# A change to a kernel

A Trainium2 kernel in raw Bass. Each change is traced through the code before it is run; then its result is given, and at the end why.

## The inputs

From the reference program:

~~~python
kernel_name = 'mk_prb_d1_jaxref_r4_a6d52a'
~~~

The reference program's inputs, by name, type and shape:

~~~text
L0_attn_x: float32 [1, 4096, 256]
L0_attn_Wq: float32 [256, 256]
L0_attn_bq: float32 [256]
L0_attn_Wk: float32 [256, 256]
L0_attn_bk: float32 [256]
L0_attn_Wv: float32 [256, 256]
L0_attn_bv: float32 [256]
L0_attn_Wo: float32 [256, 256]
L0_attn_bo: float32 [256]
L0_attn_gamma: float32 [256]
L0_attn_beta: float32 [256]
L0_attn_W1: float32 [256, 1024]
L0_attn_b1: float32 [1024]
L0_attn_W2: float32 [1024, 256]
L0_attn_b2: float32 [256]
L0_ffn_gate_w: float32 [8, 256]
L0_ffn_gate_b: float32 [8]
L0_ffn_up_w: float32 [8, 816, 256]
L0_ffn_up_b: float32 [8, 816]
L0_ffn_gp_w: float32 [8, 816, 256]
L0_ffn_gp_b: float32 [8, 816]
L0_ffn_down_w: float32 [8, 256, 816]
L0_ffn_down_b: float32 [8, 256]
~~~

## The kernel

This version passes the check below. Parts that the changes do not touch are left out, as marked.

~~~python
import concourse.bass as bass
from concourse import mybir
from collections import namedtuple
from contextlib import ExitStack
import numpy as np
F32, F32R = mybir.dt.float32, mybir.dt.float32r
I32, U32 = mybir.dt.int32, mybir.dt.uint32
ALU, ACT, AX = mybir.AluOpType, mybir.ActivationFunctionType, mybir.AxisListType
ds = bass.ds
P = 128
S, D, H, DH, WIN = 4096, 256, 8, 32, 64
KC = D // P
F1 = 4 * D
FC1 = F1 // P
E, F = 8, 816
NT = S // P
GT = 4
FILLS = 6
GN = GT * P
NG = S // GN
# ... lines 21 to 25 left out
BT = 2 * P
NF = 2 * S // BT
NS = (2 * S + E * (P - 1)) // P - 2 * NF
NB = NF + NS
SLOTS = NF * BT + NS * P
REC = D + 2
FCH = 7
FR = F - (FCH - 1) * P
# ... lines 34 to 36 left out
DWW = FCH * D
ROWS_AT = 4
DV = 4
GA = 3
# ... lines 41 to 44 left out
C_ID, C_TRI, C_ONE, C_REV, C_TOK, C_BLK = 0, P, 2 * P, 3 * P, 3 * P + E, 3 * P + E + NT
C_EPS = C_BLK + NB
# ... lines 47 to 73 left out
SEGMENTS = dict(lead=LEAD, first=FIRST, mid=TURN, last=LAST, tail=TAIL)
assert all(len(uses) % 2 == 0 for uses in SEGMENTS.values())
Turn = namedtuple("Turn", "seg g f")
LEADING, OPENING, CLOSING, TRAILING = Turn("lead", 0, 0), Turn("first", 0, 0), Turn("last", NG - 1, NG - 2), Turn("tail", NG, NG - 1)
def uses_before(turn, count):
# ... lines 79 to 83 left out
    if turn.seg == "tail":
        return lead + opening + (NG - 2) * middle + count(LAST)
# ... lines 86 to 94 left out
def turned_rows(turn, n):
    return 1 - n, t_count(1 - n, turn.g * GT + GT, 1 if turn.seg == "last" else 2, turn)
# ... lines 97 to 102 left out
def program(nc, x, wq, wk, wv, wo, w1, w2, gate, rows, cols, gu_rec, dw_rec, bi_rec, const, out):
    xt_dram = nc.dram_tensor("xt_dram", (KC, P, PADROWS), F32, kind="Internal").ap().rearrange("k p s -> p k s")
    xs_dram = nc.dram_tensor("xs_dram", (SLOTS, REC), F32, kind="Internal").ap()
    with ExitStack() as ctx:
        def sems(names):
            return [ctx.enter_context(nc.semaphore(n)) for n in names.split()]
        def phase():
            stack = ExitStack()
            def tile(name, shape, dtype=F32):
                return stack.enter_context(nc.sbuf_tensor(name, [P, *shape] if isinstance(shape, list) else shape, dtype))
# ... lines 113 to 118 left out
        ident, eps = cst[:, C_ID:C_ID + P], cst[:, C_EPS:C_EPS + 1]
        xn = tile("xn", [NT, D])
        blk_e = tile("blk_e", (1, 2 * NB), I32)
# ... lines 122 to 159 left out
        rb, fold = tile("rb", [NB, E]), tile("fold", [NT, E])
        rbs, new = tile("rbs", [NB]), tile("new", [NB])
# ... lines 162 to 176 left out
        third, tile = phase()
        raw_gu = tile("raw_gu", [2, GUW])
        xr = tile("xr", [2, 2, REC])
        raw_dw = tile("raw_dw", [2, DWW])
        bias = tile("bias", [2, BIW])
# ... lines 182 to 188 stand in the diff
        kept, dest = tile("kept", [4], U32), tile("dest", [4], U32)
        kept_w, wgt = tile("kept_w", [2, 2]), tile("wgt", [2, 2])
        third.close()
        const_loaded, small_loaded, zrec_ready, xs_filled, pads_filled = sems("const_loaded small_loaded zrec_ready xs_filled pads_filled")
        late_loaded, sd_warm, xw_zero, first_hi = sems("late_loaded sd_warm xw_zero first_hi")
        wraw_loaded = sems("wraw_loaded_0 wraw_loaded_1 wraw_loaded_2 wraw_loaded_3 wraw_loaded_4")
        wraw_hi, wraw_split = sems("wraw_hi wraw_split")
        xg_loaded = sems(" ".join(f"xg_loaded_{g}" for g in range(NG)))
        xt_stored = sems("xt_stored_0 xt_stored_1 xt_stored_2 xt_stored_3")
        stats6, stats_ready, sd_ready, rstd_ready, shift_ready, xn_ready = sems("stats6 stats_ready sd_ready rstd_ready shift_ready xn_ready")
        xt_full, gate_zero, gate_full, lt_copied, logits_full = sems("xt_full gate_zero gate_full lt_copied logits_full")
        xt_copied = sems("xt_copied_0 xt_copied_1")
        route, route_exp, weights_ready, slots_ready, counts_kept, rank_ready, jump_ready, slot_step = sems("route route_exp weights_ready slots_ready counts_kept rank_ready jump_ready slot_step")
        staged, = sems("staged")
        scattered = sems("scattered_0 scattered_1")
        win_loaded, xw_hi, xw_split, xres_loaded = sems("win_loaded xw_hi xw_split xres_loaded")
        m_full, m_free = sems("m_full_0 m_full_1"), sems("m_free_0 m_free_1")
        m_hi, = sems("m_hi")
        s_full, masked = sems("s_full masked")
        t_full, t_free = sems("t_full_0 t_full_1"), sems("t_free_0 t_free_1")
        k_kept, v_kept = sems("k_kept v_kept")
        nbq_ready, probs_ready, share_kept, share_ready = sems("nbq_ready probs_ready share_kept share_ready")
        bo_ready, xb_ready, ln6, ln_stats, ln_sd, ln_rstd, scaled, x2_ready, x2_half, x2_summed = sems(
            "bo_ready xb_ready ln6 ln_stats ln_sd ln_rstd scaled x2_ready x2_half x2_summed")
# ... lines 213 to 218 stand in the diff
        y_sent = sems("y_sent_0 y_sent_1")
        out_stored, = sems("out_stored")
        x_g = x.rearrange("(g t p) d -> g p t d", t=GT, p=P)
        out_g = out.rearrange("(g t p) d -> g p t d", t=GT, p=P)
        DENSE = [(wq, wq_s, KC, D), (wk, wk_s, KC, D), (wv, wv_s, KC, D), (w1, w1_s, KC, F1), (w2, w2_s, FC1, D)]
        passed = dict(zip((mybir.EngineType.SP, mybir.EngineType.Pool, mybir.EngineType.DVE), sems("passed_sp passed_pool passed_dve")))
# ... lines 225 to 230 left out
        def wait_first_done(eng):
            for stored in xt_stored:
                eng.wait_ge(stored, 16 * (NG // GH))
# ... lines 234 to 249 left out
        def ring(c):
            return c % 3 if c < FCH - 1 else 3
        def before(b, c):
            n = FCH * b + (c - 2 if 3 <= c < FCH - 1 else c - 3 if c < 3 else 0)
            return None if isinstance(b, int) and n <= 0 else n
        def settle(eng):
            eng.sem_inc(passed[eng.engine])
        def through(b, p, n):
            return (b - p) * (n // 2) + n
        def blocks_of(eng, body):
            body(0, 0)
            body(1, 1)
            with eng.Fori(0, (NF - 4) // 2) as i:
                body(i * 2 + 2, 0)
                body(i * 2 + 3, 1)
            for b in range(NF - 2, NB):
                body(b, b % 2)
        def tiles_of(b):
            return 1 if isinstance(b, int) and b >= NF else 2
        def sent_by(b, p):
            return 16 * sum(tiles_of(n) for n in range(p, b, 2))
        def gu_cols(c):
            return slice(c * GUC, (c + 1) * GUC if c < FCH - 1 else GUW)
        def turns_of(eng, turn):
            turn(OPENING)
            with eng.Fori(0, NG - 2) as f:
# ... lines 276 to 279 left out
        def _(sp):
# ... lines 281 to 292 left out
            def fill_pad():
                sp.wait_ge(zrec_ready, 2)
                sp.dma_start(xt_dram[:, :, WIN + S:PADROWS], zrec[:, 0:KC * WIN].rearrange("p (k s) -> p k s", k=KC)).then_inc(pads_filled, 16)
            def store_xt(g):
                wait_copied(sp, g + 1)
                sp.dma_start(xt_dram[:, :, WIN + g * GN:WIN + (g + 1) * GN], xt[:, g % GH]).then_inc(xt_stored[g % GH], 16)
            def fill(n):
                tiles = SLOTS // P
                first, last = n * tiles // FILLS, (n + 1) * tiles // FILLS
                sp.dma_start(xs_dram.rearrange("(n p) c -> p n c", p=P)[:, first:last, :],
                             across(zrec[:, :], [P, last - first, REC])).then_inc(xs_filled, 16)
# ... lines 304 to 314 left out
            for g in range(GH, NG):
# ... lines 316 to 322 left out
            for g in range(GH + 1, NG):
# ... lines 324 to 330 left out
            def load_record(dst, records, b, loaded):
                e = sp.value_load(blk_e[0:1, ds(b, 1)], min_val=0, max_val=E - 1)
                new = sp.value_load(blk_e[0:1, ds(b + NB, 1)], min_val=0, max_val=1)
# ... lines 334 to 339 left out
            def load_rows_of(b, p, wait=True):
# ... lines 341 to 345 left out
                if tiles_of(b) == 2:
                    sp.dma_start(xr[:, p], xs_dram[ds(b * BT, BT), :].rearrange("(t p) c -> p t c", p=P)).then_inc(xr_loaded[p], 16)
                else:
                    sp.dma_start(xr[:, p, 0], xs_dram[ds((b + NF) * P, P), :]).then_inc(xr_loaded[p], 16)
            def load_dw(b, p, wait=True):
                if wait:
                    sp.wait_ge(dw_split, (b - 1) * DV)
                    settle(sp)
                    sp.wait_ge(dw_split_pool, (b - 1) * (FCH - DV))
                settle(sp)
                e = sp.value_load(blk_e[0:1, ds(b, 1)], min_val=0, max_val=E - 1)
                new = sp.value_load(blk_e[0:1, ds(b + NB, 1)], min_val=0, max_val=1)
                whole, tail = slice(0, DWW - D), slice(DWW - D, DWW)
                for at, of, cs in ((slice(0, P), slice(0, P), whole), (slice(0, WIN), slice(0, WIN), tail), (slice(WIN, P), slice(0, WIN), tail)):
                    sp.dma_start(raw_dw[at, p, cs], dw_rec[ds(e, 1), of, cs].rearrange("o p w -> p (o w)"), cond=new).then_inc(dw_loaded[p], 16)
            def load_bias(b, p, wait=True):
# ... lines 362 to 364 left out
                load_record(bias[:, p], bi_rec, b, bi_loaded[p])
# ... lines 366 to 373 left out
            with sp.Fori(0, NG - 3) as f:
# ... lines 375 to 378 left out
            turn(Turn("mid", NG - 2, NG - 3))
            b, n = late_value(Turn("mid", NG - 2, NG - 3), GT)
# ... lines 381 to 386 left out
            sp.wait_ge(m_full[b], n + 1)
            for k in range(2):
                sp.wait_ge(scattered[k], 16 * NT)
            sp.wait_ge(xs_filled, 16 * FILLS)
            for b in range(2):
# ... lines 392 to 400 stand in the diff
            load_gu(2, 0)
            load_rows_of(2, 0)
            load_bias(2, 0)
            def load_block(b, p):
                load_gu(b, p)
                load_dw(b - 1, 1 - p)
                load_rows_of(b, p)
                load_bias(b, p)
            with sp.Fori(0, (NF - 4) // 2) as i:
                load_block(i * 2 + 3, 1)
                load_block(i * 2 + 4, 0)
            for b in range(NF - 1, NB):
                load_block(b, b % 2)
            load_dw(NB - 1, (NB - 1) % 2)
            for p in range(2):
                sp.wait_ge(y_sent[p], sent_by(NB, p))
            sp.wait_ge(out_stored, 16 * NG)
        @block.gpsimd
        def _(pool):
# ... lines 420 to 431 left out
            def split_window(g, cs):
                pool.wait_ge(win_loaded, g * 16)
                settle(pool)
                nc.gpsimd.tensor_copy(xw_h[:, :, cs], xwin[:, :, cs]).then_inc(xw_hi, 1)
                pool.wait_ge(xw_hi, g + 1)
                nc.gpsimd.tensor_tensor(xw_l[:, :, cs], xwin[:, :, cs], xw_h[:, :, cs].bitcast(F32), ALU.subtract).then_inc(xw_split, 1)
            def split_first_window():
                pool.wait_ge(zrec_ready, 2)
                for part in (xw_h, xw_l):
                    nc.gpsimd.tensor_copy(part[:, :, 0:WIN], zrec[:, 0:KC * WIN].rearrange("p (k s) -> p k s", k=KC)).then_inc(xw_zero, 1)
                for g, to, of in ((0, slice(WIN, WIN + GN), slice(0, GN)), (1, slice(WIN + GN, WN), slice(0, WIN))):
# ... lines 443 to 446 left out
                    for k in range(KC):
                        ins = nc.gpsimd.tensor_tensor(xw_l[:, k, to], xt[:, g, k, of], xw_h[:, k, to].bitcast(F32), ALU.subtract)
# ... lines 449 to 451 left out
            def split_dense(n):
# ... lines 453 to 456 left out
                pieces = [slice(at, at + GN) for at in range(0, chunks * width, GN)]
                for cs in pieces:
                    ins = nc.gpsimd.tensor_copy(hi[:, cs], w[:, cs])
                ins.then_inc(wraw_hi, 1)
                pool.wait_ge(wraw_hi, n + 1)
                for cs in pieces:
                    ins = nc.gpsimd.tensor_tensor(lo[:, cs], w[:, cs], hi[:, cs].bitcast(F32), ALU.subtract)
# ... lines 464 to 484 left out
            split_window(1, slice(WIN, WN))
# ... lines 486 to 498 left out
            follow(nc.gpsimd.tensor_tensor(rt[11][:, :, :], src[:, :, :], rt[5][:, :, :], ALU.subtract))
# ... lines 500 to 524 left out
            def residual(g):
                pool.wait_ge(xres_loaded, g * 16 + 16)
                for j in range(GT):
# ... lines 528 to 530 left out
                    nc.gpsimd.tensor_tensor(xres[:, j, :], xres[:, j, :], b2_b, ALU.add).then_inc(x2_summed, 1)
            pool.wait_ge(xs_filled, 16 * FILLS)
            pool.wait_ge(weights_ready, 1)
            with pool.Fori(0, NG - 2) as g:
# ... lines 535 to 540 left out
                split_window(g + 2, slice(WIN, WN))
                settle(pool)
            scatter(NG - 2)
            residual(NG - 2)
            add_bias(NG - 1)
            scatter(NG - 1)
            residual(NG - 1)
            wait_dense_done(pool)
            def keep_meta(b, p):
                pool.wait_ge(xr_loaded[p], through(b, p, 16))
                settle(pool)
                n = tiles_of(b)
                nc.gpsimd.tensor_copy(kept[:, 2 * p:2 * p + n], xr[:, p, 0:n, D].bitcast(U32)).then_inc(y_kept, 1)
                nc.gpsimd.tensor_copy(kept_w[:, p, 0:n], xr[:, p, 0:n, D + 1]).then_inc(y_kept, 1)
            def use_meta(b, p):
                pool.wait_ge(y_kept, b * 2 + 2)
                settle(pool)
                if not isinstance(b, int) or b >= 2:
                    pool.wait_ge(y_sent[p], sent_by(b, p) if isinstance(b, int) else (b - p) * 16)
                    settle(pool)
                n = tiles_of(b)
                nc.gpsimd.tensor_copy(dest[:, 2 * p:2 * p + n], kept[:, 2 * p:2 * p + n]).then_inc(meta_ready, 1)
                nc.gpsimd.tensor_copy(wgt[:, p, 0:n], kept_w[:, p, 0:n]).then_inc(meta_ready, 1)
            def dw_low(b, p, c):
# ... lines 565 to 571 stand in the diff
                    pool.wait_ge(h_split, b * FCH + c)
                    settle(pool)
                pool.wait_ge(hhi_ready, b * FCH + (c + 1))
                n = tiles_of(b) * P
                low = ht[0:m, p, 1, c, 0:n] if c < FCH - 1 else ht[WIN:WIN + m, p, 0, c, 0:n]
                nc.gpsimd.tensor_tensor(low, hf[0:m, ring(c), 0:n], ht[0:m, p, 0, c, 0:n].bitcast(F32), ALU.subtract).then_inc(h_split, 1)
                if c == FCH - 1:
                    pool.wait_ge(h_split, b * FCH + FCH)
            def send(b, p):
                pool.wait_ge(y_ready, b + 1)
                if not isinstance(b, int) or b >= 1:
                    settle(pool)
                    pool.wait_ge(y_sent[1 - p], sent_by(b, 1 - p) if isinstance(b, int) else (b + p) * 16)
                settle(pool)
                for t in range(tiles_of(b)):
                    index = dest[:, 2 * p + t:2 * p + t + 1]
# ... lines 588 to 594 stand in the diff
                        dw_low(b - 1, 1 - p, DV + c)
                    if c == 2:
# ... lines 597 to 605 stand in the diff
                    send(b - 2, p)
            for b in range(3):
                body(b, b % 2)
# ... lines 609 to 619 stand in the diff
                act.wait_ge(stats_ready, g * GT + GT)
                nc.scalar.activation(sd[:, g % 2], mv[:, g % 2, :, 1], ACT.Sqrt, bias=eps).then_inc(sd_ready, 1)
            def normalise_group(g):
                act.wait_ge(shift_ready, g + 1)
                for t in range(GT):
                    nc.scalar.activation(xn[:, g * GT + t, :], rows_in(g)[:, t, :], ACT.Identity, bias=shift[:, g % 2, t:t + 1],
                                         scale=rstd[:, g % 2, t:t + 1]).then_inc(xn_ready, 1)
            def copy_group(g):
# ... lines 628 to 632 left out
                nc.scalar.activation(xt[:, g % GH, 0, :], bank[2 * (g % 2)][:, :], ACT.Copy).then_inc(xt_copied[0], 1)
            def copy_logits(h):
                act.wait_ge(gate_full, h + 1)
                nc.scalar.activation(lt[:, h, :], bank[4 + h][:, :], ACT.Copy).then_inc(lt_copied, 1)
# ... lines 637 to 644 left out
            def v_copy(at, j):
                b, n = m_use(f"V{j}", at)
                bk = full(f"V{j}", at)
                nc.scalar.activation(v[:, j, :, :], bk[:, 0:D].rearrange("p (h d) -> p h d", d=DH), ACT.Copy).then_inc(m_free[b], 1)
            def v_late(at, j):
                b, n = late_value(at, j)
                act.wait_ge(t_full[b], n)
                nc.scalar.activation(v[:, j, :, :], t_bank[b][:, 0:D].rearrange("p (h d) -> p h d", d=DH), ACT.Copy).then_inc(t_free[b], 1)
            def v_front(at):
                b, n = m_use("V1", at)
                act.wait_ge(m_full[b], n + 1)
                nc.scalar.activation(v[:, 0, :, :], v[:, GT, :, :], ACT.Copy).then_inc(v_kept, 1)
# ... lines 657 to 663 left out
            def pt_copy(at, j, r):
                act.wait_ge(t_full[r % 2], t_count(r % 2, at.g * GT + j, r // 2 + 1, at))
                nc.scalar.activation(pt[:, r].rearrange("p a n -> p (a n)"), t_bank[r % 2][:, :], ACT.Copy).then_inc(t_free[r % 2], 1)
            def shares_copy(at, j):
                act.wait_ge(t_full[0], t_count(0, at.g * GT + j, 3, at))
                nc.scalar.activation(shares[:, j % 2, :], t_bank[0][:, 0:D], ACT.Copy).then_inc(t_free[0], 1)
            def x2_hi(at):
                for n in range(2):
                    b, uses = turned_rows(at, n)
                    act.wait_ge(t_full[b], uses)
                    nc.scalar.activation(x2t_h[:, :, n * BT:(n + 1) * BT], t_bank[b][:, :].rearrange("p (k c) -> p k c", k=KC), ACT.Copy).then_inc(m_hi, 1)
            def gelu(at):
                for c in range(FC1):
# ... lines 677 to 682 left out
                    nc.scalar.activation(h_h[:, c, :], h1[:, c % 2, :], ACT.Copy).then_inc(gelu_hi, 1)
# ... lines 684 to 688 left out
            for g in range(NG):
                if 1 <= g < NG - 1:
# ... lines 691 to 696 left out
                if g == GH + 1:
# ... lines 698 to 700 left out
                    nc.scalar.activation(nbq[:, :], col[:, 0:KC], ACT.Copy, scale=-SCALE).then_inc(nbq_ready, 1)
# ... lines 702 to 704 left out
            copy_group(NG - 1)
            act.wait_ge(rstd_ready, NG)
# ... lines 707 to 714 left out
            def turn(at):
                g, more = at.g, at.seg != "last"
                for j in range(GT):
# ... lines 718 to 721 left out
                    elif j < GT - 1:
                        probs(at, j + 1, 0)
                    elif more:
                        v_copy(at, 2)
                    pt_copy(at, j, 2)
                    if more and j == 2:
# ... lines 728 to 731 left out
                    if more and j == 2:
# ... lines 733 to 739 left out
                    if more and j == 2:
                        v_front(at)
                        v_copy(at, 1)
                    elif more and j == GT - 1:
# ... lines 744 to 750 left out
                if more:
# ... lines 752 to 754 left out
                nc.scalar.activation(sd2[:, :], mv2[:, :, 1], ACT.Sqrt, bias=eps).then_inc(ln_sd, 1)
# ... lines 756 to 758 left out
            def rows_hi(b, p):
                act.wait_ge(ct_full, b + 1)
                n = tiles_of(b) * P
                nc.scalar.activation(xt_h[:, p, :, 0:n], bank[4][:, :].rearrange("p (k c) -> p k c", k=KC)[:, :, 0:n], ACT.Copy).then_inc(ct_hi, 1)
            def gate_bias(b, p, c):
                act.wait_ge(gu_full, b * FCH + (c + 1))
                n = tiles_of(b) * P
                if c < FCH - 1:
                    nc.scalar.activation(gs[:, ring(c), 0:n], bank[ring(c)][:, 0:n], ACT.Identity, bias=bias[:, p, c:c + 1]).then_inc(gs_ready, 1)
                else:
                    nc.scalar.activation(gs[WIN:WIN + FR, 3, 0:n], bank[3][0:FR, 0:n], ACT.Identity, bias=bias[0:FR, p, c:c + 1]).then_inc(gs_ready, 1)
            def silu(b, p, c):
                m = P if c < FCH - 1 else FR
                act.wait_ge(z_ready, b * FCH + (c + 1))
                n = tiles_of(b) * P
                nc.scalar.activation(hf[0:m, ring(c), 0:n], hf[0:m, ring(c), 0:n], ACT.Silu).then_inc(hf_ready, 1)
                if c == 0 and (not isinstance(b, int) or b >= 2):
                    act.wait_ge(y_full, b - 1)
                act.wait_ge(hf_ready, b * FCH + (c + 1))
                nc.scalar.activation(ht[0:m, p, 0, c, 0:n], hf[0:m, ring(c), 0:n], ACT.Copy).then_inc(hhi_ready, 1)
            def gu_high(b, p, c):
                if c == FCH - GA:
                    act.wait_ge(gu_loaded[p], through(b, p, 16))
                    if not isinstance(b, int) or b >= 2:
                        act.wait_ge(gu_full, (b - 1) * FCH)
                nc.scalar.activation(gu_s[p][:, 0, gu_cols(c)], raw_gu[:, p, gu_cols(c)], ACT.Copy).then_inc(gu_hi_act, 1)
            def dw_high(b, p):
                act.wait_ge(dw_loaded[p], through(b, p, 48))
# ... lines 787 to 793 stand in the diff
                for c in range(FCH + 1):
                    if c < FCH:
                        gate_bias(b, p, c)
                    if c >= 1:
# ... lines 798 to 813 stand in the diff
        def _(dve):
            nc.vector.memset(sd[:, 1], 1.0).then_inc(sd_warm, 1)
            def statistics(g):
                dve.wait_ge(xg_loaded[g], 16)
                for t in range(GT):
# ... lines 819 to 857 left out
            def route_second():
                link(nc.vector.scalar_tensor_tensor(rt[3][:, :, :], one1[:, :, :], -3e38, logits[:, :, :], ALU.mult, ALU.add))
                pick(rt[3], r1[2], one2, rt[4], r1[3])
                link(nc.vector.tensor_tensor(rt[7][:, :, :], logits[:, :, :], spread(r1[0][:, :], big), ALU.subtract))
                link(nc.vector.tensor_tensor(r1[5][:, :], r1[2][:, :], r1[0][:, :], ALU.subtract))
# ... lines 863 to 884 left out
            def route_starts():
# ... lines 886 to 892 left out
                link(nc.vector.tensor_tensor(pairs[:, E - 1:E], halves[:, E - 1:E], pairs[:, E - 1:E], ALU.subtract))
# ... lines 894 to 901 left out
                link(nc.vector.tensor_scalar(ends[:, :], ends[:, :], float(NF), None, ALU.min))
                full = r8[4]
                link(nc.vector.tensor_tensor(full[:, 1:E], ends[:, 1:E], ends[:, 0:E - 1], ALU.subtract))
# ... lines 905 to 909 left out
                link(nc.vector.tensor_tensor(r8[11][:, :], singles[:, :], single[:, :], ALU.subtract))
                link(nc.vector.tensor_tensor(r8[12][:, :], ends[:, :], full[:, :], ALU.subtract))
                link(nc.vector.tensor_scalar(r8[13][:, :], r8[12][:, :], float(BT), None, ALU.mult))
                link(nc.vector.tensor_scalar(r8[14][:, :], full[:, :], float(BT), None, ALU.mult))
                link(nc.vector.tensor_scalar(r8[16][:, :], r8[11][:, :], float(P), float(NF * BT), ALU.mult, ALU.add))
# ... lines 915 to 918 left out
            def route_blocks():
                for at, end, ends in ((0, NF, r8[3]), (NF, NB, r8[10])):
# ... lines 921 to 924 left out
                link(nc.vector.tensor_copy(new[0:1, :], cst[0:1, C_ONE:C_ONE + NB]))
                link(nc.vector.tensor_tensor(new[0:1, 2:NB], rbs[0:1, 2:NB], rbs[0:1, 0:NB - 2], ALU.not_equal))
                link(nc.vector.tensor_copy(blk_e[0:1, NB:2 * NB], new[0:1, :]))
                nc.vector.tensor_copy(blk_e[0:1, 0:NB], rbs[0:1, :]).then_inc(slots_ready, 1)
# ... lines 929 to 976 left out
            def attention_stats(at, j):
# ... lines 978 to 985 left out
                nc.vector.scalar_tensor_tensor(x2[:, j, :], x2[:, j, :], mv2[:, j, 0:1], gam_b, ALU.subtract, ALU.mult).then_inc(scaled, 1)
# ... lines 987 to 993 left out
            def x2_lo(at, n):
# ... lines 995 to 997 left out
                cs = slice(n * BT, (n + 1) * BT)
                nc.vector.tensor_tensor(x2t_l[:, :, cs], t_bank[b][:, :].rearrange("p (k c) -> p k c", k=KC), x2t_h[:, :, cs].bitcast(F32), ALU.subtract).then_inc(t_free[b], 1)
            def gelu_lo(g, c):
                dve.wait_ge(gelu_hi, g * FC1 + (c + 1))
                nc.vector.tensor_tensor(h_l[:, c, :], h1[:, c % 2, :], h_h[:, c, :].bitcast(F32), ALU.subtract).then_inc(gelu_split, 1)
            def dense_sum(at, j):
# ... lines 1004 to 1006 left out
                dve.wait_ge(x2_summed, at.f * GT + (j + 1))
# ... lines 1008 to 1013 left out
            for g in range(NG):
                if g + 1 < NG:
                    shift_group(g + 1)
                if g + 2 < NG:
# ... lines 1018 to 1020 left out
                if g == NG - 2:
# ... lines 1022 to 1026 left out
            copy_group(NG - 1)
# ... lines 1028 to 1035 left out
            def turn(at):
                g, more = at.g, at.seg != "last"
                for j in range(GT):
                    ahead = more or j < GT - 1
                    mask = end if at.seg == "last" and j == GT - 2 else mid
# ... lines 1041 to 1053 left out
                    if more and j == 2:
# ... lines 1055 to 1061 left out
                    elif j == 1 and at.seg == "first":
                        keep_counts(at)
                    elif j == 0:
                        dense_sum(at, 0)
                        dense_sum(at, 1)
                    elif j == 1 and at.seg != "first":
                        dense_sum(at, 2)
                    normalise(at, j)
                    if more and j == 2:
                        k_copy(at, 1)
                    if at.seg == "first":
                        if j == 1:
                            route_starts()
                        elif j == 2:
                            route_weights()
                        elif j == 3:
                            route_blocks()
                if at.seg != "first":
                    dve.wait_ge(x2_summed, at.f * GT + GT)
# ... lines 1081 to 1092 left out
            gelu_lo(NG - 1, FC1 - 1)
            def gu_high(b, p, c):
                if c == 0:
                    if not isinstance(b, int) or b >= 2:
                        dve.wait_ge(gu_full, (b - 1) * FCH)
                        settle(dve)
                    dve.wait_ge(gu_loaded[p], through(b, p, 16))
                nc.vector.tensor_copy(gu_s[p][:, 0, gu_cols(c)], raw_gu[:, p, gu_cols(c)]).then_inc(gu_hi, 1)
            def gu_low(b, p, c):
                if c < FCH - GA:
                    dve.wait_ge(gu_hi, b * (FCH - GA) + (c + 1))
# ... lines 1104 to 1113 stand in the diff
                if n is not None:
                    dve.wait_ge(h_split, n)
                m = tiles_of(b) * P
                if c < FCH - 1:
                    nc.vector.scalar_tensor_tensor(hf[:, ring(c), 0:m], bank[ring(c)][:, BT:BT + m], bias[:, p, FCH + c:FCH + c + 1], gs[:, ring(c), 0:m],
                                                   ALU.add, ALU.mult).then_inc(z_ready, 1)
                else:
                    nc.vector.scalar_tensor_tensor(hf[0:FR, 3, 0:m], bank[3][WIN:WIN + FR, 0:m], bias[WIN:WIN + FR, p, FCH + c:FCH + c + 1], gs[WIN:WIN + FR, 3, 0:m],
                                                   ALU.add, ALU.mult).then_inc(z_ready, 1)
            def rows_lo(b, p):
                dve.wait_ge(ct_hi, b + 1)
                n = tiles_of(b) * P
                nc.vector.tensor_tensor(xt_l[:, p, :, 0:n], bank[4][:, :].rearrange("p (k c) -> p k c", k=KC)[:, :, 0:n], xt_h[:, p, :, 0:n].bitcast(F32),
                                        ALU.subtract).then_inc(ct_split, 1)
            def weigh(b, p):
                dve.wait_ge(y_full, b + 1)
                dve.wait_ge(meta_ready, b * 2 + 2)
                if not isinstance(b, int) or b >= 2:
                    dve.wait_ge(y_sent[p], sent_by(b, p) if isinstance(b, int) else (b - p) * 16)
                for t in range(tiles_of(b)):
                    ins = nc.vector.tensor_scalar(ys[:, p, t, :], bank[5 + p][:, t * D:(t + 1) * D], wgt[:, p, t:t + 1], None, ALU.mult)
                ins.then_inc(y_ready, 1)
            def body(b, p):
                dve.wait_ge(bi_loaded[p], through(b, p, 16))
                more = not isinstance(b, int) or b < NB - 1
                for c in range(FCH):
                    up_times_gate(b, p, c)
                    if more and c < FCH - GA:
                        gu_low(b + 1, 1 - p, c)
                    if c == 2 and (not isinstance(b, int) or b >= 2):
# ... lines 1144 to 1158 stand in the diff
                        gu_high(0, 0, c)
                    gu_low(0, 0, c)
            gu_first(0, 1)
            dense_sum(TRAILING, 0)
            gu_first(2, 3)
            dense_sum(TRAILING, 1)
            rows_lo(0, 0)
            gu_first(4, 5)
            dense_sum(TRAILING, 2)
            gu_first(6)
            dense_sum(TRAILING, 3)
            wait_dense_done(dve)
            for p in range(2):
# ... lines 1172 to 1186 stand in the diff
        def _(pe):
            def passes(dst, lhs, rhs, start, stop):
                nc.tensor.matmul(dst, lhs[0], rhs[0], start=start, stop=False)
                nc.tensor.matmul(dst, lhs[0], rhs[1], start=False, stop=False)
                return nc.tensor.matmul(dst, lhs[1], rhs[0], start=False, stop=stop)
# ... lines 1192 to 1211 left out
            def take(name, at, after=()):
# ... lines 1213 to 1217 left out
                if not isinstance(n, int) or n > 0:
                    pe.wait_ge(m_free[b], n)
                return m_bank[b], m_full[b]
            every = slice(None)
            def parts(w, k, cs):
                return [w[:, part, k, cs] for part in range(2)]
            def pair(h, l, *index):
                return [h[index], l[index]]
            def query(at, c):
                bk, full = take(f"Q{c}", at)
                for k in range(KC):
                    ins = passes(bk[:, :], parts(wq_s, k, slice(c * P, (c + 1) * P)), pair(xw_h, xw_l, every, k, slice(WIN, WIN + GN)), k == 0, k == KC - 1)
                ins.then_inc(full, 1)
            def keys_lead(n):
                c, half = n // 2, n % 2
                bk, full = take(f"K{n}", LEADING)
                for k in range(KC):
                    ins = passes(bk[:, 0:WN // 2], parts(wk_s, k, slice(c * P, (c + 1) * P)),
                                 pair(xw_h, xw_l, every, k, slice(half * WN // 2, (half + 1) * WN // 2)), k == 0, k == KC - 1)
                ins.then_inc(full, 1)
            def keys(at, c):
                bk, full = take(f"K{c}", at)
                for k in range(KC):
                    ins = passes(bk[:, :], parts(wk_s, k, slice(c * P, (c + 1) * P)), pair(xw_h, xw_l, every, k, slice(P, WN)), k == 0, k == KC - 1)
                ins.then_inc(full, 1)
            def values(at, j):
                bk, full = take(f"V{j}", at)
                for k in range(KC):
                    ins = passes(bk[:, 0:D], pair(xw_h, xw_l, every, k, slice(j * P, (j + 1) * P)), parts(wv_s, k, every), k == 0, k == KC - 1)
                ins.then_inc(full, 1)
            def values_late(at, j):
                b, n = late_value(at, j)
                pe.wait_ge(t_free[b], n)
                for k in range(KC):
                    ins = passes(t_bank[b][:, 0:D], pair(xw_h, xw_l, every, k, slice(j * P, (j + 1) * P)), parts(wv_s, k, every), k == 0, k == KC - 1)
                ins.then_inc(t_full[b], 1)
            def scores(at, j):
# ... lines 1255 to 1257 left out
                for c in range(KC):
                    for r in range(PAIRS):
                        rows = slice(r * DH, (r + 1) * DH)
# ... lines 1261 to 1302 left out
            def widen(at):
                bk, full = take("F0", at)
                for n in range(2):
                    b, uses = turned_rows(at, n)
                    pe.wait_ge(t_free[b], uses + 1)
                    cs = slice(n * BT, (n + 1) * BT)
# ... lines 1309 to 1354 left out
            turn_group(NG - 1)
# ... lines 1356 to 1359 left out
            wait_copied(pe, NG)
# ... lines 1361 to 1373 left out
            def turn(at):
                g, more = at.g, at.seg != "last"
# ... lines 1376 to 1404 left out
                if more:
# ... lines 1406 to 1408 left out
                if more:
# ... lines 1410 to 1413 left out
                if more:
# ... lines 1415 to 1420 left out
                if more:
# ... lines 1422 to 1425 left out
                if more:
# ... lines 1427 to 1432 left out
                if more:
# ... lines 1434 to 1439 left out
            def turn_rows(b, p):
                pe.wait_ge(xr_loaded[p], through(b, p, 16))
                pe.wait_ge(ct_split, b)
                for k in range(KC):
                    for t in range(tiles_of(b)):
                        ins = nc.tensor.transpose(bank[4][:, k * BT + t * P:k * BT + (t + 1) * P], xr[:, p, t, k * P:(k + 1) * P], ident)
                ins.then_inc(ct_full, 1)
            def gate_up(b, p):
                pe.wait_ge(ct_split, b + 1)
                rows = tiles_of(b) * P
                for c in range(FCH):
                    pe.wait_ge(gu_split, b * FCH + (c + 1))
                    n = before(b, c)
                    if n is not None:
                        pe.wait_ge(z_ready, n)
                    w = P if c < FCH - 1 else GRW
                    for part in range(2 if c < FCH - 1 else 1):
                        for k in range(KC):
                            o = c * GUC + (k * 2 * P + part * P if c < FCH - 1 else k * GRW)
                            ins = passes(bank[ring(c)][0:w, part * BT:part * BT + rows], [gu_s[p][:, i, o:o + w] for i in range(2)],
                                         [xt_h[:, p, k, 0:rows], xt_l[:, p, k, 0:rows]], k == 0, k == KC - 1)
                    ins.then_inc(gu_full, 1)
                    if c == ROWS_AT - 1 and (not isinstance(b, int) or b < NB - 1):
                        turn_rows(b + 1, 1 - p)
            def down(b, p):
                if isinstance(b, int) and b == 0:
                    wait_dense_done(pe)
                pe.wait_ge(dw_split, b * DV + DV)
                pe.wait_ge(h_split, b * FCH + FCH)
                if not isinstance(b, int) or b >= 2:
                    pe.wait_ge(y_ready, b - 1)
                for t in range(tiles_of(b)):
                    for c in range(FCH - 1):
# ... lines 1473 to 1484 stand in the diff
                if not isinstance(b, int) or b >= 1:
                    down(b - 1, 1 - p)
            narrow(TRAILING, 0, range(FC1))
            narrow(TRAILING, 1, range(FC1))
            turn_rows(0, 0)
            narrow(TRAILING, 2, range(FC1))
            narrow(TRAILING, 3, range(FC1))
            blocks_of(pe, body)
            down(NB - 1, (NB - 1) % 2)
def kernel(**inputs):
# ... lines 1495 to 1508 left out
    for c in range(FCH):
        for k in range(KC):
# ... lines 1511 to 1514 left out
            else:
                o = c * GUC + k * GRW
                gu[:, :, o:o + FR] = gate_t[:, k, :, c * P:F]
                gu[:, :, o + WIN:o + WIN + FR] = up_t[:, k, :, c * P:F]
# ... lines 1519 to 1521 left out
    down = down.reshape(E, FCH, P, D).transpose(0, 2, 1, 3).reshape(E, P, DWW)
    bi = np.zeros((E, P, BIW), np.float32)
    for n, (name, last) in enumerate((("gp_b", 0), ("up_b", WIN))):
        v = a["L0_ffn_" + name]
        bi[:, :, n * FCH:n * FCH + FCH - 1] = v[:, 0:(FCH - 1) * P].reshape(E, FCH - 1, P).transpose(0, 2, 1)
        bi[:, last:last + FR, n * FCH + FCH - 1] = v[:, (FCH - 1) * P:F]
# ... lines 1528 to 1539 left out
~~~

## The check

Each version is built for the chip and then run in the instruction-level simulator with its race detector on. The run must end, and the outputs must be finite and agree with the reference within bounds. A version can fail by a data race, a semaphore race, a deadlock, NaN or inf, wrong values, a read of memory that it has not written, or a refusal by the build. The simulator fills memory that was never written with NaN and refuses most reads of bytes that still belong to an earlier tile.

## Change 1, to the kernel above

~~~diff
--- before.py
+++ after.py
@@ -182,7 +182,7 @@
         assert 2 * GUW <= 3 * 2 * KC * D + WT * D + 2 * KC * WN
         gs, hf = (tile(n, [4, BT]) for n in ("gs", "hf"))
         gu_s = [tile(n, [2, GUW], F32R) for n in ("gu_s1", "gu_s0")][::-1]
-        dw_s = tile("dw_s", [2, 2, DWW], F32R)
+        dw_s = [tile(n, [2, DWW], F32R) for n in ("dw_s1", "dw_s0")][::-1]
         xt_h, xt_l = (tile(n, [2, KC, BT], F32R) for n in ("xt_h", "xt_l"))
         ht = tile("ht", [2, 2, FCH, BT], F32R)
         ys = tile("ys", [2, 2, D])
@@ -213,6 +213,7 @@
         gelu_hi, gelu_split = sems("gelu_hi gelu_split")
         gu_loaded, dw_loaded, bi_loaded, xr_loaded = (sems(f"{n}_0 {n}_1") for n in ("gu_loaded", "dw_loaded", "bi_loaded", "xr_loaded"))
         gu_hi, gu_hi_act, gu_split, dw_hi, dw_split, dw_split_pool = sems("gu_hi gu_hi_act gu_split dw_hi dw_split dw_split_pool")
+        silu_warm, = sems("silu_warm")
         ct_full, ct_hi, ct_split = sems("ct_full ct_hi ct_split")
         gu_full, gs_ready, z_ready, hf_ready, hhi_ready, h_split, pad_high = sems("gu_full gs_ready z_ready hf_ready hhi_ready h_split pad_high")
         y_full, y_ready, y_kept, meta_ready = sems("y_full y_ready y_kept meta_ready")
@@ -392,9 +393,9 @@
                 load_rows_of(b, b, False)
             b, n = m_use(f"F{FC1 - 1}", CLOSING)
             sp.wait_ge(m_full[b], n + 1)
+            load_dw(0, 0, False)
             load_bias(0, 0, False)
             load_bias(1, 1, False)
-            load_dw(0, 0, False)
             load_dw(1, 1, False)
             wait_dense_done(sp)
             store_out(NG - 1)
@@ -565,7 +566,7 @@
                 cs = slice(c * D, (c + 1) * D)
                 if c == DV:
                     pool.wait_ge(dw_hi, b * 2 + 2)
-                nc.gpsimd.tensor_tensor(dw_s[:, p, 1, cs], raw_dw[:, p, cs], dw_s[:, p, 0, cs].bitcast(F32), ALU.subtract).then_inc(dw_split_pool, 1)
+                nc.gpsimd.tensor_tensor(dw_s[p][:, 1, cs], raw_dw[:, p, cs], dw_s[p][:, 0, cs].bitcast(F32), ALU.subtract).then_inc(dw_split_pool, 1)
             def h_low(b, p, c):
                 m = P if c < FCH - 1 else FR
                 if c == FCH - 1:
@@ -588,7 +589,6 @@
                     nc.gpsimd.indirect_dma_start(out, bass.IndirectOffsetOnAxis(index, 0), ys[:, p, t, :], None,
                                                  bounds_check=S - 1, oob_is_err=False, compute_op=ALU.add).then_inc(y_sent[p], 16)
             def body(b, p):
-                more = not isinstance(b, int) or b < NB - 1
                 for c in range(FCH):
                     h_low(b, p, c)
                     if c < FCH - DV and (not isinstance(b, int) or b >= 1):
@@ -597,9 +597,6 @@
                         keep_meta(b, p)
                         if not isinstance(b, int) or b >= 1:
                             use_meta(b - 1, 1 - p)
-                    if c == ROWS_AT and not more:
-                        for n in range(DV, FCH):
-                            dw_low(b, p, n)
                 if isinstance(b, int) and b == 2:
                     pool.wait_ge(out_stored, 16 * NG)
                 if not isinstance(b, int) or b >= 2:
@@ -609,11 +606,17 @@
             with pool.Fori(0, (NF - 4) // 2) as i:
                 body(i * 2 + 3, 1)
                 body(i * 2 + 4, 0)
-            for b in range(NF - 1, NB):
+            for b in range(NF - 1, NB - 1):
                 body(b, b % 2)
-            send(NB - 2, (NB - 2) % 2)
-            use_meta(NB - 1, (NB - 1) % 2)
-            send(NB - 1, (NB - 1) % 2)
+            last, side = NB - 1, (NB - 1) % 2
+            for c in range(DV, FCH):
+                dw_low(last - 1, 1 - side, c)
+            keep_meta(last, side)
+            use_meta(last - 1, 1 - side)
+            send(last - 2, side)
+            use_meta(last, side)
+            send(last - 1, 1 - side)
+            send(last, side)
         @block.scalar
         def _(act):
             def sqrt_group(g):
@@ -787,7 +790,7 @@
                 if not isinstance(b, int) or b >= 2:
                     act.wait_ge(y_full, b - 1)
                 for cs in (slice(0, DV * D), slice(DV * D, DWW)):
-                    nc.scalar.activation(dw_s[:, p, 0, cs], raw_dw[:, p, cs], ACT.Copy).then_inc(dw_hi, 1)
+                    nc.scalar.activation(dw_s[p][:, 0, cs], raw_dw[:, p, cs], ACT.Copy).then_inc(dw_hi, 1)
             def body(b, p):
                 act.wait_ge(bi_loaded[p], through(b, p, 16))
                 more = not isinstance(b, int) or b < NB - 1
@@ -798,16 +801,22 @@
                         silu(b, p, c - 1)
                     if c == ROWS_AT and more:
                         rows_hi(b + 1, 1 - p)
-                    elif c == ROWS_AT:
+                    if c == 1 and not more:
                         dw_high(b, p)
-                if more:
+                if more and (not isinstance(b, int) or b >= 1):
                     for c in range(FCH - GA, FCH):
                         gu_high(b + 1, 1 - p, c)
                     dw_high(b, p)
             for c in range(FCH - GA, FCH):
                 gu_high(0, 0, c)
             rows_hi(0, 0)
+            nc.scalar.activation(xt_h[:, 1, 0, 0:1], eps, ACT.Silu).then_inc(silu_warm, 1)
+            act.wait_ge(x2_summed, NG * GT)
+            act.wait_ge(silu_warm, 1)
+            dw_high(0, 0)
             wait_dense_done(act)
+            for c in range(FCH - GA, FCH):
+                gu_high(1, 1, c)
             act.wait_ge(pad_high, 2)
             blocks_of(act, body)
         @block.vector
@@ -1104,10 +1113,22 @@
                 else:
                     dve.wait_ge(gu_hi_act, b * GA + (c + 1 - (FCH - GA)))
                 nc.vector.tensor_tensor(gu_s[p][:, 1, gu_cols(c)], raw_gu[:, p, gu_cols(c)], gu_s[p][:, 0, gu_cols(c)].bitcast(F32), ALU.subtract).then_inc(gu_split, 1)
+            def dw_low_rest(b, p):
+                dve.wait_ge(dw_hi, b * 2 + 2)
+                cs = slice(DV * D, DWW)
+                nc.vector.tensor_tensor(dw_s[p][:, 1, cs], raw_dw[:, p, cs], dw_s[p][:, 0, cs].bitcast(F32), ALU.subtract).then_inc(dw_split_pool, FCH - DV)
+            def h_low(b, p, c):
+                m = P if c < FCH - 1 else FR
+                dve.wait_ge(hhi_ready, b * FCH + (c + 1))
+                if c == FCH - 1:
+                    dve.wait_ge(h_split, b * FCH + c)
+                n = tiles_of(b) * P
+                low = ht[0:m, p, 1, c, 0:n] if c < FCH - 1 else ht[WIN:WIN + m, p, 0, c, 0:n]
+                nc.vector.tensor_tensor(low, hf[0:m, ring(c), 0:n], ht[0:m, p, 0, c, 0:n].bitcast(F32), ALU.subtract).then_inc(h_split, 1)
             def dw_low(b, p):
                 dve.wait_ge(dw_hi, b * 2 + 1)
                 cs = slice(0, DV * D)
-                nc.vector.tensor_tensor(dw_s[:, p, 1, cs], raw_dw[:, p, cs], dw_s[:, p, 0, cs].bitcast(F32), ALU.subtract).then_inc(dw_split, DV)
+                nc.vector.tensor_tensor(dw_s[p][:, 1, cs], raw_dw[:, p, cs], dw_s[p][:, 0, cs].bitcast(F32), ALU.subtract).then_inc(dw_split, DV)
             def up_times_gate(b, p, c):
                 dve.wait_ge(gs_ready, b * FCH + (c + 1))
                 n = before(b, c)
@@ -1144,15 +1165,46 @@
                         weigh(b - 2, p)
                     if more and c == ROWS_AT:
                         rows_lo(b + 1, 1 - p)
-                    elif c == ROWS_AT:
-                        dw_low(b, p)
                 if not isinstance(b, int) or b < NB - 2:
                     for c in range(FCH - GA):
                         gu_high(b + 2, p, c)
-                if more:
-                    for c in range(FCH - GA, FCH):
-                        gu_low(b + 1, 1 - p, c)
-                    dw_low(b, p)
+                for c in range(FCH - GA, FCH):
+                    gu_low(b + 1, 1 - p, c)
+                dw_low(b, p)
+            def body_first():
+                dve.wait_ge(bi_loaded[0], 16)
+                for c in range(FCH):
+                    up_times_gate(0, 0, c)
+                    gu_low(1, 1, c)
+                    if c == ROWS_AT:
+                        rows_lo(1, 1)
+            def body_second():
+                dve.wait_ge(bi_loaded[1], 16)
+                for c in range(FCH):
+                    up_times_gate(1, 1, c)
+                    if c == 2:
+                        dw_low(0, 0)
+                    if c >= FCH - DV:
+                        gu_high(2, 0, c - (FCH - DV))
+                        gu_low(2, 0, c - (FCH - DV))
+                    if c == ROWS_AT:
+                        rows_lo(2, 0)
+                for c in range(FCH - GA):
+                    gu_high(3, 1, c)
+                for c in range(FCH - GA, FCH):
+                    gu_low(2, 0, c)
+                dw_low(1, 1)
+            def body_last(b, p):
+                dve.wait_ge(bi_loaded[p], through(b, p, 16))
+                weigh(b - 2, p)
+                for c in range(FCH):
+                    up_times_gate(b, p, c)
+                    if c:
+                        h_low(b, p, c - 1)
+                    if c == 2:
+                        dw_low(b, p)
+                        dw_low_rest(b, p)
+                h_low(b, p, FCH - 1)
             def gu_first(*chunks):
                 for c in chunks:
                     if c < FCH - GA:
@@ -1172,15 +1224,16 @@
                 nc.vector.tensor_copy(ht[:, p, 0, FCH - 1, :], cst[:, C_HOT:C_HOT + 1].to_broadcast([P, BT])).then_inc(pad_high, 1)
             for c in range(FCH - GA):
                 gu_high(1, 1, c)
-            body(0, 0)
-            body(1, 1)
+            body_first()
+            body_second()
             body(2, 0)
             body(3, 1)
             with dve.Fori(0, (NF - 6) // 2) as i:
                 body(i * 2 + 4, 0)
                 body(i * 2 + 5, 1)
-            for b in range(NF - 2, NB):
+            for b in range(NF - 2, NB - 1):
                 body(b, b % 2)
+            body_last(NB - 1, (NB - 1) % 2)
             for b in (NB - 2, NB - 1):
                 weigh(b, b % 2)
         @block.tensor
@@ -1473,12 +1526,12 @@
                         if t == 0 and c >= DV:
                             pe.wait_ge(dw_split_pool, b * (FCH - DV) + (c - DV + 1))
                         passes(bank[5 + p][:, t * D:(t + 1) * D], [ht[:, p, i, c, t * P:(t + 1) * P] for i in range(2)],
-                               [dw_s[:, p, i, c * D:(c + 1) * D] for i in range(2)], c == 0, False)
+                               [dw_s[p][:, i, c * D:(c + 1) * D] for i in range(2)], c == 0, False)
                     if t == 0:
                         pe.wait_ge(dw_split_pool, b * (FCH - DV) + (FCH - DV))
                     for i in range(2):
                         ins = nc.tensor.matmul(bank[5 + p][:, t * D:(t + 1) * D], ht[:, p, 0, FCH - 1, t * P:(t + 1) * P],
-                                               dw_s[:, p, i, DWW - D:DWW], start=False, stop=i == 1)
+                                               dw_s[p][:, i, DWW - D:DWW], start=False, stop=i == 1)
                 ins.then_inc(y_full, 1)
             def body(b, p):
                 gate_up(b, p)
~~~

### Trace

1. Hunks in order.
 - `dw_s` becomes two tiles, `dw_s1` then `dw_s0`, each [2, DWW] F32R; the list is reversed.
 - New semaphore `silu_warm`.
 - SP: `load_dw(0, 0, False)` moves ahead of two bias loads.
 - Pool `dw_low` uses new indexing; `more` and the last block's `dw_low` are removed; `body(NB-1)` becomes an explicit tail without `h_low`.
 - ACT: `dw_high` of the last block moves from c=4 to c=1; `dw_high(0,0)` and `gu_high(1,1,c)` move ahead of the blocks; a warm-up Silu writes `xt_h[:,1,0,0:1]`.
 - DVE: new `dw_low_rest` (increments `dw_split_pool`), new `h_low` (increments `h_split`), and `body_first`, `body_second`, `body_last`.
 - PE: new `dw_s` indexing only.

2. Constants. BT=256, NF=32, NS=9208//128-64=7, NB=39. The last block is 38, side 0; `NB-2`=37, side 1. FR=48 and DWW=1792. One `dw_s` half takes 2*1792*4=14336 bytes, two take 28672, the same as the old tile. No growth. The assert above concerns unseen aliasing and is unchanged.

3. Does the reversed list keep the names straight? `dw_s[0]` is `dw_s0`, `dw_s[1]` is `dw_s1`. ACT writes `dw_s[p][:, 0, cs]`, Pool and DVE write `[:, 1, cs]`, and PE reads `dw_s[p][:, i, ...]` for i in 0,1. Shapes agree everywhere.

4. ACT start. `dw_high(0, 0)` now runs before `wait_dense_done(act)`, after `x2_summed >= NG*GT`. Which dense tile lies under `dw_s0` is in left-out lines, so this is not decided. The SP load now precedes the bias loads; it still follows the same `m_full` wait. The counts hold: block 0 gives `dw_hi`=2, and body(0) skips both calls by `b >= 1`, so body(1) gives 4. `gu_hi_act` reaches 3, then 6 ahead of the blocks; body(1) takes it to 9. No chunk is doubled or lost.

5. Warm-up Silu. It reads `eps` and writes one column of `xt_h` side 1. The real write is ACT's `rows_hi(1, 1)`, behind `act.wait_ge(silu_warm, 1)`, and PE reads side 1 only after `ct_split >= 2`. Closed by that wait.

6. DVE body_first and body_second. `gu_low(1,1,c)` runs for all seven c: c 0..3 wait `gu_hi` 5..8, supplied by the printed `gu_high(1, 1, c)` loop; c 4..6 wait `gu_hi_act` 4..6, supplied early by ACT. In body_second, `gu_high(2,0,0..3)` and `gu_low(2,0,0..3)` run at c=3..6, with `gu_hi` 9..12. `gu_high(2,0,0)` waits `gu_full >= 7`, already implied by finishing block 0. `gu_high(3,1,0)` waits `gu_full >= 14`; `gate_up(1)` needs `z_ready` up to 10 and `gu_split` 14, both issued earlier. `dw_low(0,0)` at c=2 precedes what `down(0)` needs. No cycle.

7. Middle trip. `body(b)` on DVE keeps its order of `gu_low(b+1, 4..6)` and then `dw_low(b)`. At b=37 this gives `gu_low(38)`, which PE's `gate_up(38)` needs. `body_last` drops the `gu` work for block 39 as before.

8. Last block, progress. ACT `dw_high(38)` at c=1 waits `y_full >= 37`, and PE issued `down(36)` before `gate_up(38)`. SP `load_dw(38)` waits `dw_split` 148 and `dw_split_pool` 111, supplied by DVE `dw_low(36)` and Pool body(37). `weigh(36)` at the front waits `meta_ready` 74, from `use_meta(36)` in Pool body(37), c=2. The Pool tail does `use_meta(37)`, `send(36)`, `use_meta(38)`, `send(37)`, `send(38)`, matching DVE's weigh order. No deadlock appears.

9. `h_split` in the last block. Blocks 0..37 are incremented by Pool; block 38 now by DVE. Does anything make DVE's first increment wait for Pool's last? Pool's chunk (37,c) brings the count to 260+c: chunk 4 gives 264, chunk 5 265, chunk 6 266. DVE at block 38:
 - c=0: `before(38,0)`=263.
 - c=1: wait 264, then `h_low(38,0,0)`, whose only wait is `hhi_ready >= 267`, then `.then_inc(h_split, 1)`.
 - c=2: wait 265, then `z` writes `hf[:, 2]`.
 At c=1 only Pool's chunk 4 is known to be done. ACT's `hhi_ready` 267 follows ACT's own copies, `hf_ready` and `y_full` 37, none of which waits for Pool's chunks 5 and 6. `down(36)` needs only `h_split` 259. So Pool's (37,5) and DVE's (38,0) increments are unordered.

10. Consequence. DVE's wait for 265 can be met by Pool's 264 plus DVE's own one. It then overwrites `hf[:, 2]`, which Pool's (37,5) may still read, since ring(5)=2. Pool's own `wait_ge(h_split, b*FCH+c)` =265 at chunk 6 has the same two possible sources. PE's `down(37)` waits `h_split >= 266`; Pool at 264 plus DVE's (38,0) and (38,1) also meets it. Before the change every increment came from one in-order queue of waits.

11. `dw_split_pool`. Pool's `dw_low(37,1,4..6)` now follows body(37), including `send(35,1)`, which can sit on `y_ready` and `y_sent`. DVE's `dw_low_rest(38)` adds 3 after `dw_hi >= 78`. That chain runs through ACT `dw_high(38)` and `load_dw(38)`, which needs only 111. Nothing orders Pool's 112..114 before DVE's +3. `down(37)` waits 112, 113, 114 and can be released by block 38's increment, with `dw_s1` low chunks 4..6 unwritten for block 37. The `weigh(36)` wait puts Pool only at c=2 of body(37), so it does not close this.

12. Operands. DVE `h_low` at c=6 reads `hf[0:48]` and `ht[0:48]`, both starting in quadrant 0, and writes partitions 64..111; its `h_split >= 272` and PE's 273 count correctly once the earlier increments are in. The instruction is legal.

13. Weighing. Progress, shapes and the early-block counts hold. The early `dw_s0` write cannot be settled from the printed lines. The two counters shared by Pool and DVE without a handover are visible faults: `h_split` is met first, at DVE's wait for 265 in block 38, and `dw_split_pool` next. Data races follow from the same hole, but the ambiguous wait comes first. The forecast is a semaphore race.

Verdict before the run: it fails with a semaphore race (chance of passing: 17 in 100).

### Result

The version failed with a semaphore race.

~~~text
SemaphoreRace: DVE (I-6267) increments semaphore 208:h_split from 266 to 267 and is not ordered after Pool (I-2844)'s wait for it >= 265, which can be met by Pool (I-2842) (incremented it to 265) and also by this update: on hardware the wait may pass after either.
~~~

## Trying a fix

Steps 9 and 10 found this: Pool's `h_split` wait for 265 (I-2844) can count DVE's block 38 increment, 266 to 267 (I-6267). Step 11's `dw_split_pool` has the same slip. DVE must wait for Pool's totals, 266 and 114, before first adding to either.

~~~diff
--- before.py
+++ after.py
@@ -1116,4 +1116,5 @@
             def dw_low_rest(b, p):
                 dve.wait_ge(dw_hi, b * 2 + 2)
+                dve.wait_ge(dw_split_pool, b * (FCH - DV))
                 cs = slice(DV * D, DWW)
                 nc.vector.tensor_tensor(dw_s[p][:, 1, cs], raw_dw[:, p, cs], dw_s[p][:, 0, cs].bitcast(F32), ALU.subtract).then_inc(dw_split_pool, FCH - DV)
@@ -1121,5 +1122,5 @@
                 m = P if c < FCH - 1 else FR
                 dve.wait_ge(hhi_ready, b * FCH + (c + 1))
-                if c == FCH - 1:
+                if c in (0, FCH - 1):
                     dve.wait_ge(h_split, b * FCH + c)
                 n = tiles_of(b) * P
~~~

Only Pool can supply 266 and 114, so DVE's additions follow every increment that the earlier waits count. Pool reaches both totals without block 38: it needs DVE's `z_ready` and `weigh(35)` from body(37), and ACT's block 37 copies. No deadlock is expected. PE's final 273 and 117 stay the same. The remaining risk is a hidden data race under the early `dw_s0` write, whose aliasing lines are left out. Chance of passing: 80 in 100.

The patched version passed the check.

The pass confirms that the waits for 266 and 114 leave no race or deadlock that the check finds; the patched version was not run on a chip. It cures the `h_split` fault. The `dw_split_pool` wait follows from the code but was not tested alone. Given up is some overlap: DVE's block 38 low parts now wait for Pool's block 37 ones, at c=2 also behind `send(35, 1)`.

## Why change 1 failed

The message shows a wait that two different increments can meet: an increment that can stand in for one that the wait counts must be ordered after that wait or, as in the patched version, after the increments that the wait counts. Before the change Pool's single queue supplied that order for both counters.

A chip could be harmed (not run). One early DVE increment lets DVE overwrite `hf[:, 2]` under Pool's read. A second lets PE start `down(37)` before the low parts of chunks 5 and 6 exist.

The trace in hindsight. The forecast of the trace was right, and steps 9 and 10 decided it. Step 13 is false in "met first, at DVE's wait for 265": the message names Pool's wait for 265, I-2844.

Step 11's `dw_split_pool` fault stands by the code but was not reported, and in the patched version DVE waits for 114 before it adds 3. Step 4 left the memory under `dw_s0` open on left-out lines; the patched version keeps that early write, and its pass shows nothing about the chip.

To carry over. When part of the work moves from one engine to another but keeps the same counting semaphore, check that the new engine's first increment is ordered after every lower-threshold wait on it, or after the increments that those waits count, not only that the totals agree; otherwise give the new engine its own counter.
